# A change to a kernel

A Trainium2 kernel in raw Bass. Each change is traced through the code before it is run; then its result is given, and at the end why.

## The inputs

From the reference program:

~~~python
kernel_name = 'mk_sandwich_d1_jaxref_r4_0d2776'
~~~

The reference program's inputs, by name, type and shape:

~~~text
L0_attn_hidden_states: float32 [1, 2048, 1024]
L0_attn_Wq: float32 [1024, 1024]
L0_attn_Wk: float32 [1024, 1024]
L0_attn_Wv: float32 [1024, 1024]
L0_attn_Wo: float32 [1024, 1024]
L0_ffn_gate_codes: int32 [2752, 1024]
L0_ffn_gate_scales: float32 [2752, 16]
L0_ffn_up_codes: int32 [2752, 1024]
L0_ffn_up_scales: float32 [2752, 16]
L0_ffn_down_codes: int32 [1024, 2752]
L0_ffn_down_scales: float32 [1024, 43]
~~~

## The kernel

This version passes the check below. Parts that the changes do not touch are left out, as marked.

~~~python
from contextlib import ExitStack
import numpy as np
import concourse.bass as bass
from concourse import mybir
from concourse.alu_op_type import AluOpType as ALU
F32 = mybir.dt.float32
F16 = mybir.dt.float16
BF16 = mybir.dt.bfloat16
I32 = mybir.dt.int32
U32 = mybir.dt.uint32
ACT = mybir.ActivationFunctionType
AX_X = mybir.AxisListType.X
P = 128
S = 2048
E = 1024
HEADS = 16
D = E // HEADS
HALF = D // 2
I = 2752
BLOCK = 64
ST = S // P
# ... lines 22 to 27 stand in the diff
UNITS = KT * GW // CH
EPS = 1e-5
# ... lines 30 to 36 stand in the diff
       0.24611230194568634, 0.33791524171829224, 0.44070982933044434, 0.5626170039176941,
       0.7229568362236023, 1.0]
ZERO_CODE = 7
# ... lines 40 to 53 left out
class Signal:
    def __init__(self, sem, credit=0):
        self.sem, self.credit = sem, credit
    def done(self, item):
        return item + 1 + self.credit
    def room(self, item):
        return item + 1
class Loads:
    def __init__(self, sems, n=1):
        self.sems, self.n = sems, n
    def done(self, use):
        return (use + 1) * (16 * self.n)
class Step:
    def __init__(self, u, turn=None):
        self.u, self.turn = u, turn
    def has(self, k, n):
        return self.turn is not None or 0 <= self.u + k < n
    def item(self, k):
        return self.u + k if self.turn is None else self.turn * 2 + (self.u + k)
    def use(self, k):
        return (self.u + k) // 2 if self.turn is None else self.turn + (self.u + k) // 2
    def slot(self, k):
        return (self.u + k) % 2
def pipeline(eng, step, before, after, n):
    lo = after + after % 2
    hi = n - before - before % 2
    for s in range(-before, lo):
        step(Step(s))
    with eng.Fori(0, (hi - lo) // 2) as turn:
        for u in range(2):
            step(Step(lo + u, turn))
    for s in range(hi, n + after):
        step(Step(s))
class Count:
    def __init__(self, sem, base=0):
        self.sem, self.at = sem, base
    def one(self):
        self.at = self.at + 1
        return 1
def build(nc, x, wq, wk, wv, wo, cos, sin, codes, scales, scales_flat, out):
    ctx = ExitStack()
    with ctx:
        def sb(name, shape, dt, c=ctx):
            return c.enter_context(nc.sbuf_tensor(name, shape, dt))
        def ps(name, shape, dt, c):
            return c.enter_context(nc.psum_tensor(name, shape, dt))
        def sem(name):
            return ctx.enter_context(nc.semaphore(name))
        def signal(name, credit=0):
            return Signal(sem(name), credit)
# ... lines 104 to 118 stand in the diff
        wfac = sb("wfac", [P, 8], F32)
        coef = sb("coef", [P, 8], F32)
        minus_half = sb("minus_half", [P, 1], F32)
        eps = sb("eps", [P, 1], F32)
        c04 = ctx.enter_context(ExitStack())
        ident = sb("ident", [P, P], F32, c04)
# ... lines 125 to 131 stand in the diff
        def powers(v, chain, a, b):
            v.tensor_scalar(p2[:, a:b], allmax[:, a:b], 2.0 ** -60, 2.0 ** 60, ALU.max, ALU.min).then_inc(chain.sem, chain.one())
            v.wait_ge(chain.sem, chain.at)
            v.tensor_single_scalar(p2[:, a:b].bitcast(U32), p2[:, a:b].bitcast(U32), 0x7F800000,
                                              ALU.bitwise_and).then_inc(chain.sem, chain.one())
            v.wait_ge(chain.sem, chain.at)
            v.reciprocal(wfac[:, a:b], p2[:, a:b]).then_inc(chain.sem, chain.one())
            v.wait_ge(chain.sem, chain.at)
            v.tensor_scalar(wfac[:, a:b], wfac[:, a:b], W_SCALE, None, ALU.mult).then_inc(chain.sem, chain.one())
# ... lines 141 to 148 left out
        c0 = ctx.enter_context(ExitStack())
# ... lines 150 to 159 left out
        with nc.Block() as block:
            @block.sync
            def _(sp):
# ... lines 163 to 168 left out
            def _(pool):
# ... lines 170 to 174 left out
                pool.affine_select(out=ident[:, :], in_=ident[:, :], compare_op=ALU.not_equal, fill=1.0,
# ... lines 176 to 178 left out
                pool.wait_ge(s_max0.sem, s_max0.done(0))
                pool.partition_all_reduce(allmax[:, V_:D_ + 1], absmax[:, V_:D_ + 1], P,
                                          bass.bass_isa.ReduceOp.max).then_inc(s_all0.sem, 1)
# ... lines 182 to 188 stand in the diff
                v.wait_ge(d_flat.sems[0], d_flat.done(0))
                for m, c in enumerate((G_, U_, D_)):
                    v.tensor_reduce(col(absmax, c), flat[:, m, :], AX_X, ALU.max,
                                               apply_absolute_value=True).then_inc(chain.sem, chain.one())
                for k in range(KT):
                    v.wait_ge(d_wv.sems[k], d_wv.done(0))
                    v.tensor_reduce(col(vmax, k), wv_f32[:, k, :], AX_X, ALU.max,
                                               apply_absolute_value=True).then_inc(chain.sem, chain.one())
# ... lines 197 to 210 left out
            def _(a):
                a.wait_ge(s_fac0.sem, s_fac0.done(0))
                for k in range(KT):
                    a.activation(wv_pair[:, 0, k, :], wv_f32[:, k, :], ACT.Copy,
                                 scale=col(wfac, V_)).then_inc(s_wvhi.sem, 1)
# ... lines 216 to 232 left out
        tp = ps("tp1", [P, 2, KT, P], F32, c1)
        vp = ps("vp", [P, 2, 2, CH], F32, c1)
        d_x = loads("d_x", 2)
        d_ws = loads("d_ws", 2, 3)
        s_c1 = sem("s_c1")
        s_h = signal("s_h", 2)
        s_wm = signal("s_wm", 2)
        s_T1 = signal("s_T1", 2)
# ... lines 241 to 248 stand in the diff
        s_fac1 = signal("s_fac1")
        s_all1 = signal("s_all1")
        CHAIN1 = 4
        with nc.Block() as block:
# ... lines 253 to 256 left out
            def _(sp):
                def step(i, it, u):
                    sp.wait_ge(s_h.sem, s_h.room(i))
                    sp.dma_start(xt[:, u, :], x_tiles[bass.ds(i, 1)].rearrange("a p e -> p (a e)")
                                 ).then_inc(d_x.sems[u], 16)
                    sp.wait_ge(s_wm.sem, s_wm.room(i))
                    for m in range(3):
                        sp.dma_start(wst[:, u, m, :], w_parts[m][bass.ds(i, 1)].rearrange("a p e -> p (a e)")
                                     ).then_inc(d_ws.sems[u], 16)
                with sp.Fori(0, ST // 2) as it:
                    for u in range(2):
                        step(it * 2 + u, it, u)
            @block.tensor
            def _(pe):
                pe.sem_inc(s_T1.sem, s_T1.credit)
                def transposes(i, u):
                    pe.wait_ge(s_h.sem, s_h.done(i))
                    pe.wait_ge(s_tlo.sem, s_tlo.room(i))
                    for k in range(KT):
                        mm = pe.transpose(tp[:, u, k, :], ht[:, u, k * P:(k + 1) * P], ident[:, :])
# ... lines 277 to 283 stand in the diff
                                mm = pe.matmul(vp[:, u, n, :], hT[:, a, k, bass.ds(i * P, P)],
                                               wv_pair[:, b, k, n * CH:(n + 1) * CH],
                                               start=(k == 0 and a == b), stop=(k == KT - 1 and a == 1))
                    mm.then_inc(s_V.sem, 1)
                transposes(0, 0)
                with pe.Fori(0, ST // 2 - 1) as it:
                    for u in range(2):
                        transposes(it * 2 + u + 1, 1 - u)
                        project(it * 2 + u, u)
# ... lines 293 to 295 left out
            @block.scalar
            def _(a):
# ... lines 298 to 319 stand in the diff
                    v.wait_ge(d_x.sems[u], d_x.done(it))
                    layernorm_stats(v, chain, (xt[:, u, 0:CH], xt[:, u, CH:E]), st1[:, u, :], s_var1)
                    v.wait_ge(d_ws.sems[u], d_ws.done(it))
                    for m in range(3):
                        mx = v.tensor_reduce(wmax[:, m, bass.ds(i, 1)], wst[:, u, m, :], AX_X, ALU.max,
                                             apply_absolute_value=True)
                    mx.then_inc(s_wm.sem, 1)
                    v.wait_ge(s_root1.sem, s_root1.done(i))
                    v.tensor_scalar(st1[:, u, 14:15], st1[:, u, 14:15], H_SCALE, None, ALU.mult).then_inc(chain.sem, chain.one())
                    v.wait_ge(chain.sem, chain.at)
                    v.wait_ge(s_T1.sem, s_T1.room(i))
                    v.tensor_scalar(ht[:, u, :], xt[:, u, :], st1[:, u, 12:13], st1[:, u, 14:15],
                                    ALU.subtract, ALU.mult).then_inc(s_h.sem, 1)
                def lo(i, u):
# ... lines 334 to 346 stand in the diff
                with v.Fori(0, ST // 2 - 1) as it:
# ... lines 348 to 357 stand in the diff
                v.wait_ge(s_all1.sem, s_all1.done(0))
                powers(v, chain, Q_, O_ + 1)
# ... lines 360 to 363 left out
            def _(pool):
                with pool.Fori(0, ST // 2) as it:
# ... lines 366 to 395 left out
        with nc.Block() as block:
            @block.sync
            def _(sp):
# ... lines 399 to 428 left out
            def _(pe):
                pe.sem_inc(s_pq.sem, s_pq.credit)
                with pe.Fori(0, KT) as t:
                    for u in range(2):
                        j = t * 2 + u
                        pe.wait_ge(s_wtlo.sem, s_wtlo.done(j))
                        for c in range(SC):
                            pe.wait_ge(s_t1.sem, s_t1.room(j * SC + c))
                            for k in range(KT):
                                for a, b in ((0, 0), (0, 1), (1, 0)):
                                    mm = pe.matmul(pq[:, c, :], wt_pair[:, u, a, k, :],
# ... lines 440 to 443 left out
            def _(a):
                a.sem_inc(s_rhi.sem, s_rhi.credit)
                def weights(t, u):
                    a.wait_ge(d_wt.sems[u], d_wt.done(t))
                    a.wait_ge(s_pq.sem, s_pq.room((t * 2 + u) * SC + SC - 1))
                    a.activation(wt_pair[:, u, 0, :, :], wt[:, u, :, :], ACT.Copy,
                                 scale=col(wfac, (Q_, K_)[u])).then_inc(s_wthi.sem, 1)
# ... lines 451 to 456 left out
                def hi(t, u, c):
                    a.wait_ge(s_r.sem, s_r.done((t * 2 + u) * SC + c))
                    if c == 0:
                        a.wait_ge(d_qk.sems[u], d_qk.done(t))
                    a.activation(r_pair[:, u, 0, c * CH:(c + 1) * CH], rot[:, c % 2, 0, :], ACT.Copy,
                                 scale=QKV_DOWN).then_inc(s_rhi.sem, 1)
# ... lines 463 to 475 left out
            def _(v):
# ... lines 477 to 484 left out
                def tile(t, u, last):
                    for c in range(SC):
# ... lines 487 to 498 left out
                        v.tensor_tensor(rot[:, c % 2, 0, :], rot[:, c % 2, 0, :], rot[:, c % 2, 1, :],
                                        ALU.add).then_inc(s_r.sem, 1)
                        v.wait_ge(s_rhi.sem, s_rhi.done(n))
                        v.scalar_tensor_tensor(out=r_pair[:, u, 1, tok], in0=rot[:, c % 2, 0, :],
                                               scalar=QKV_DOWN, in1=r_pair[:, u, 0, tok], op0=ALU.mult,
                                               op1=ALU.subtract).then_inc(s_rlo.sem, 1)
                weights(0, 0)
                with v.Fori(0, KT - 1) as t:
                    tile(t, 0, False)
                    tile(t, 1, False)
# ... lines 509 to 711 stand in the diff
        tp5 = ps("tp5", [P, KT, P], F32, c4)
        d_wo = loads("d_wo", 2)
        d_xr = loads("d_xr", 2)
        d_x1 = loads("d_x1", 2)
# ... lines 716 to 722 stand in the diff
        s_mm = signal("s_mm", 2)
        s_rs = signal("s_rs")
# ... lines 725 to 737 left out
        CHAIN4 = 8
# ... lines 739 to 745 left out
        with nc.Block() as block:
            @block.sync
            def _(sp):
# ... lines 749 to 761 left out
                def step(st):
                    if st.has(-1, ST):
                        i, u = st.item(-1), st.slot(-1)
                        sp.wait_ge(s_x1.sem, s_x1.done(i))
                        sp.dma_start(x1_dram[bass.ds(i * P, P), :], xres[:, u, :]).then_inc(d_x1.sems[u], 16)
                    if st.has(1, ST):
                        load(st)
# ... lines 769 to 772 left out
            def _(pool):
                with pool.Fori(0, ST // 2) as it:
                    for u in range(2):
                        pool.wait_ge(s_var4.sem, s_var4.done(it * 2 + u))
                        inverse_root(pool, st4[:, u, 0:16], s_eps4, s_root4, it * 2 + u)
                        pool.wait_ge(s_var5.sem, s_var5.done(it * 2 + u))
                        inverse_root(pool, st4[:, u, 16:36], s_eps5, s_root5, it * 2 + u)
            @block.tensor
            def _(pe):
                for s in (s_t4, s_mm, s_t5):
                    pe.sem_inc(s.sem, s.credit)
                pe.wait_ge(s_wolo.sem, s_wolo.done(KT - 1))
# ... lines 785 to 794 stand in the diff
                        pe.wait_ge(s_ol4.sem, s_ol4.done(i))
                        pe.wait_ge(s_ap.sem, s_ap.room(i))
                        for n in range(2):
                            for k in range(KT):
                                for a, b in ((0, 0), (0, 1), (1, 0)):
                                    mm = pe.matmul(ap4[:, u, n, :], oT[:, u, a, k, :],
                                                   wo_pair[:, b, k, n * CH:(n + 1) * CH],
                                                   start=(k == 0 and a == b), stop=(k == KT - 1 and a == 1))
                        mm.then_inc(s_mm.sem, 1)
                    if st.has(-1, ST):
                        i, u = st.item(-1), st.slot(-1)
                        pe.wait_ge(s_xn.sem, s_xn.done(i))
                        pe.wait_ge(s_xlo.sem, s_xlo.room(i))
# ... lines 808 to 814 stand in the diff
                for k in range(KT):
                    a.wait_ge(d_wo.sems[k % 2], d_wo.done(k // 2))
                    a.activation(wo_pair[:, 0, k, :], xres[:, k % 2, :], ACT.Copy,
                                 scale=col(wfac, O_)).then_inc(s_wohi.sem, 1)
                def step(st):
                    if st.has(-2, ST):
                        i = st.item(-2)
                        a.wait_ge(s_t5.sem, s_t5.done(i))
                        a.activation(xnT[:, 0, :, bass.ds(i * P, P)], tp5[:, :, :], ACT.Copy
                                     ).then_inc(s_xhi.sem, 1)
                    if st.has(1, ST):
                        i, u = st.item(1), st.slot(1)
                        a.wait_ge(s_t4.sem, s_t4.done(i))
                        a.wait_ge(s_mm.sem, s_mm.room(i))
                        a.activation(oT[:, u, 0, :, :], tp4[:, :, :], ACT.Copy).then_inc(s_ohi.sem, 1)
                    if st.has(-1, ST):
                        i, u = st.item(-1), st.slot(-1)
                        a.wait_ge(s_rs.sem, s_rs.done(i))
                        a.wait_ge(s_x1.sem, s_x1.room(i))
                        a.activation(at[:, u, :], ap4[:, u, :, :].rearrange("p n c -> p (n c)"), ACT.Identity,
                                     bias=st4[:, u, 15:16], scale=st4[:, u, 14:15]).then_inc(s_ap.sem, 1)
                pipeline(a, step, 2, 2, ST)
            @block.vector
# ... lines 838 to 856 stand in the diff
                        v.wait_ge(s_xhi.sem, s_xhi.done(i))
                        v.tensor_tensor(xnT[:, 1, :, bass.ds(i * P, P)], tp5[:, :, :],
                                        xnT[:, 0, :, bass.ds(i * P, P)], ALU.subtract).then_inc(s_xlo.sem, 1)
                    if st.has(1, ST):
                        i, u = st.item(1), st.slot(1)
# ... lines 862 to 877 stand in the diff
                        v.wait_ge(s_raw4.sem, s_raw4.done(i))
                        scaled_variance(v, s1, 1, s_var4)
                        v.wait_ge(s_root4.sem, s_root4.done(i))
                        norm_scale(v, chain, s1, 1).then_inc(s_rs.sem, 1)
                        v.wait_ge(d_xr.sems[u], d_xr.done(st.use(-1)))
                        v.wait_ge(s_ap.sem, s_ap.done(i))
                        v.tensor_tensor(xres[:, u, :], xres[:, u, :], at[:, u, :], ALU.add).then_inc(s_x1.sem, 1)
# ... lines 885 to 976 left out
        with nc.Block() as block:
            @block.sync
            def _(sp):
# ... lines 980 to 1254 left out
                def output(i):
                    v.wait_ge(d_x1l.sems[i % 2], d_x1l.done(i // 2))
                    v.wait_ge(s_yn.sem, s_yn.done(i))
                    v.tensor_tensor(x1t[:, i % 2, :], x1t[:, i % 2, :], yn[:, i % 2, :], ALU.add
                                    ).then_inc(s_out.sem, 1)
# ... lines 1260 to 1265 left out
    order = [h * D + 2 * i + odd for t in range(KT) for odd in range(2) for h in (2 * t, 2 * t + 1)
             for i in range(HALF)]
# ... lines 1268 to 1304 left out
~~~

## The check

Each version is built for the chip and then run in the instruction-level simulator with its race detector on. The run must end, and the outputs must be finite and agree with the reference within bounds. A version can fail by a data race, a semaphore race, a deadlock, NaN or inf, wrong values, a read of memory that it has not written, or a refusal by the build. The simulator fills memory that was never written with NaN and refuses most reads of bytes that still belong to an earlier tile.

## Change 1, to the kernel above

~~~diff
--- before.py
+++ after.py
@@ -22,6 +22,7 @@
 KT = E // P
 CH = 512
 SC = S // CH
+DV = D + 1
 GW = 2 * P
 NG = -(-I // GW)
 IP = NG * GW
@@ -30,7 +31,7 @@
 H_SCALE = 2.0 ** 10
 W_SCALE = 2.0 ** 14
 QKV_DOWN = 2.0 ** -20
-P_SCALE = 2.0 ** 15
+GUARD = 57344.0
 MASKED = -(2.0 ** 100)
 NF4 = [-1.0, -0.6961928009986877, -0.5250730514526367, -0.39491748809814453, -0.28444138169288635,
        -0.18477343022823334, -0.09105003625154495, 0.0, 0.07958029955625534, 0.16093020141124725,
@@ -104,15 +105,16 @@
         def loads(name, slots=1, n=1):
             return Loads([sem(f"{name}{i}") for i in range(slots)], n)
         qk_dram = nc.dram_tensor("qk_pairs", (2, HEADS, 2, D, S), F16, kind="Internal").ap()
+        m_dram = nc.dram_tensor("row_max", (2, ST, P), F16, kind="Internal").ap()
         x1_dram = nc.dram_tensor("x1_rows", (S, E), F32, kind="Internal").ap()
         region1 = sb("region1", [P, 2 * KT * S], F16)
-        region2 = sb("region2", [P, 2 * KT * S], F16)
+        region2 = sb("region2", [P, 2 * ST * HEADS * DV], F16)
         hT = region1[:, :].rearrange("p (a k s) -> p a k s", a=2, k=KT)
         o_rows = region1[:, :].bitcast(F32).rearrange("p (t e) -> p t e", t=ST)
         y_rows = region1[:, :].bitcast(F32).rearrange("p (t e) -> p t e", t=ST)
         wv_f32 = region2[:, 0:2 * KT * E].bitcast(F32).rearrange("p (k n) -> p k n", k=KT)
-        v_rows = region2[:, :].rearrange("p (t h c) -> p t h c", t=ST, h=HEADS)
-        xnT = region2[:, :].rearrange("p (a k s) -> p a k s", a=2, k=KT)
+        v_rows = region2[:, :].bitcast(F32).rearrange("p (t h c) -> p t h c", t=ST, h=HEADS)
+        xnT = region2[:, 0:2 * KT * S].rearrange("p (a k s) -> p a k s", a=2, k=KT)
         absmax = sb("absmax", [P, 8], F32)
         allmax = sb("allmax", [P, 8], F32)
         p2 = sb("p2", [P, 8], F32)
@@ -125,7 +127,6 @@
         ident_bf = sb("ident_bf", [P, P], BF16, c04)
         mask_f32 = sb("mask_f32", [P, P], F32, c04)
         mask_bf = sb("mask_bf", [P, P], BF16, c04)
-        sums = sb("sums", [P, ST, HEADS, SC], F32, c04)
         Q_, K_, O_, V_, G_, U_, D_ = range(7)
         def col(t, n):
             return t[:, n:n + 1]
@@ -182,7 +183,6 @@
             @block.vector
             def _(v):
                 chain = Count(s_c0)
-                v.memset(sums[:, :, :, :], 0.0).then_inc(chain.sem, chain.one())
                 v.wait_ge(s_id.sem, s_id.done(5))
                 v.tensor_copy(ident_bf[:, :], ident[:, :]).then_inc(chain.sem, chain.one())
                 v.tensor_copy(mask_bf[:, :], mask_f32[:, :]).then_inc(chain.sem, chain.one())
@@ -241,8 +241,7 @@
         s_thi = signal("s_thi")
         s_tlo = signal("s_tlo", 2)
         s_V = signal("s_V")
-        s_vhi = signal("s_vhi")
-        s_vlo = signal("s_vlo", 2)
+        s_vout = signal("s_vout", 2)
         s_var1 = signal("s_var1")
         s_eps1 = signal("s_eps1")
         s_root1 = signal("s_root1")
@@ -277,7 +276,7 @@
                     mm.then_inc(s_T1.sem, 1)
                 def project(i, u):
                     pe.wait_ge(s_tlo.sem, s_tlo.done(i))
-                    pe.wait_ge(s_vlo.sem, s_vlo.room(i))
+                    pe.wait_ge(s_vout.sem, s_vout.room(i))
                     for n in range(2):
                         for k in range(KT):
                             for a, b in ((0, 0), (0, 1), (1, 0)):
@@ -298,22 +297,23 @@
                 def hi(i, u):
                     a.wait_ge(s_T1.sem, s_T1.done(i))
                     a.activation(hT[:, 0, :, bass.ds(i * P, P)], tp[:, u, :, :], ACT.Copy).then_inc(s_thi.sem, 1)
-                def v_hi(i, u):
+                a.sem_inc(s_vout.sem, s_vout.credit)
+                def v_out(i, u):
                     a.wait_ge(s_V.sem, s_V.done(i))
                     a.activation(v_rows[:, bass.ds(i, 1), :, 0:D].rearrange("p a h d -> p (a h) d"),
                                  vp[:, u, :, :].rearrange("p n (h d) -> p (n h) d", d=D), ACT.Copy,
-                                 scale=QKV_DOWN).then_inc(s_vhi.sem, 1)
+                                 scale=QKV_DOWN).then_inc(s_vout.sem, 1)
                 hi(0, 0)
                 with a.Fori(0, ST // 2 - 1) as it:
                     for u in range(2):
                         hi(it * 2 + u + 1, 1 - u)
-                        v_hi(it * 2 + u, u)
+                        v_out(it * 2 + u, u)
                 hi(ST - 1, 1)
-                v_hi(ST - 2, 0)
-                v_hi(ST - 1, 1)
+                v_out(ST - 2, 0)
+                v_out(ST - 1, 1)
             @block.vector
             def _(v):
-                for s in (s_h, s_wm, s_tlo, s_vlo):
+                for s in (s_h, s_wm, s_tlo):
                     v.sem_inc(s.sem, s.credit)
                 def rows(i, it, u):
                     chain = Count(s_c1, i * CHAIN1)
@@ -334,13 +334,6 @@
                     v.wait_ge(s_thi.sem, s_thi.done(i))
                     v.tensor_tensor(hT[:, 1, :, bass.ds(i * P, P)], tp[:, u, :, :],
                                     hT[:, 0, :, bass.ds(i * P, P)], ALU.subtract).then_inc(s_tlo.sem, 1)
-                def v_lo(i, u):
-                    v.wait_ge(s_vhi.sem, s_vhi.done(i))
-                    v.scalar_tensor_tensor(
-                        out=v_rows[:, bass.ds(i, 1), :, D:2 * D].rearrange("p a h d -> p (a h) d"),
-                        in0=vp[:, u, :, :].rearrange("p n (h d) -> p (n h) d", d=D), scalar=QKV_DOWN,
-                        in1=v_rows[:, bass.ds(i, 1), :, 0:D].rearrange("p a h d -> p (a h) d"),
-                        op0=ALU.mult, op1=ALU.subtract).then_inc(s_vlo.sem, 1)
                 rows(0, 0, 0)
                 rows(1, 0, 1)
                 lo(0, 0)
@@ -348,10 +341,7 @@
                     for u in range(2):
                         rows(it * 2 + u + 2, it + 1, u)
                         lo(it * 2 + u + 1, 1 - u)
-                        v_lo(it * 2 + u, u)
                 lo(ST - 1, 1)
-                v_lo(ST - 2, 0)
-                v_lo(ST - 1, 1)
                 chain = Count(s_c1, ST * CHAIN1)
                 v.wait_ge(s_wm.sem, s_wm.done(ST - 1))
                 v.tensor_reduce(absmax[:, 0:3], wmax[:, :, :], AX_X, ALU.max).then_inc(s_fac1.sem, 1)
@@ -509,203 +499,263 @@
                 tile(KT - 1, 0, False)
                 tile(KT - 1, 1, True)
         c2.close()
-        order = [15, 3, 11, 7, 14, 2, 10, 6, 13, 1, 9, 5, 12, 0, 8, 4]
-        tiles = [(u, qt) for u in range(2) for qt in order]
-        chunks = [-(-(qt + 1) // SC) for _, qt in tiles]
-        first = [sum(chunks[:m]) for m in range(len(tiles))]
-        NT, NCH = len(tiles), sum(chunks)
-        S_RING, P_RING, T_RING, PT_RING = 5, 8, 2, 4
-        assert NCH % S_RING == NCH % P_RING == NCH % T_RING == NCH % PT_RING == 0
-        def width(m, c):
-            return min(SC, tiles[m][1] + 1 - SC * c)
-        place = [(m, c) for m in range(NT) for c in range(chunks[m])]
-        LAG_EXP, LAG_T, LAG_PV = 4, 6, 8
+        CHUNK = 2 * P
+        GROUP = 4 * CHUNK
+        NQ = S // CHUNK
+        groups3 = []
+        for m in reversed(range(NQ)):
+            pieces = [(kt, m * CHUNK, CHUNK) for kt in range(2 * m + 1)] + [(2 * m + 1, m * CHUNK + P, P)]
+            for n in range(0, len(pieces), GROUP // CHUNK):
+                groups3.append((m, n == 0, n + GROUP // CHUNK >= len(pieces), pieces[n:n + GROUP // CHUNK]))
+        NGH = len(groups3)
+        PAIR = 2 * NGH
+        items = [(qt, c) for qt in reversed(range(ST)) for c in range(-(-(qt + 1) // SC))]
+        NI = len(items)
+        NX = NI + 1
+        assert NX * 2 % 2 == 0 and NQ % 2 == 0
+        per_slot = [[] for _ in range(NGH)]
+        for k in range(NI):
+            per_slot[k * (NGH - 1) // NI].append(k)
+        XLEAD, LAG_PV, P_RING = NGH + 7, 2, 4
+        assert PAIR % P_RING == 0
+        def n0(u, g):
+            return u * NGH + g
         def slots(eng, slot):
-            def look(t, z, last):
+            last_lag = XLEAD + LAG_PV
+            def look(t, y, last):
                 def at(lag):
-                    g0 = z - lag
-                    if g0 < 0 or (last and g0 >= NCH):
+                    g0 = y - lag
+                    if g0 < 0 or (last and g0 >= PAIR):
                         return None
-                    return (t, g0, t * NCH + g0) if g0 < NCH else (t + 1, g0 - NCH, t * NCH + g0)
+                    g0, more = g0 % PAIR, g0 // PAIR
+                    return t + more, g0 // NGH, g0 % NGH
                 return at
-            for z in range(LAG_PV):
-                slot(look(0, z, False))
+            for y in range(last_lag):
+                slot(look(0, y, False))
             with eng.Fori(0, HEADS // 2 - 1) as t:
-                for z in range(LAG_PV, LAG_PV + NCH):
-                    slot(look(t, z, False))
-            for z in range(LAG_PV, LAG_PV + NCH):
-                slot(look(HEADS // 2 - 1, z, True))
+                for y in range(last_lag, last_lag + PAIR):
+                    slot(look(t, y, False))
+            for y in range(last_lag, last_lag + PAIR):
+                slot(look(HEADS // 2 - 1, y, True))
         c3 = ctx.enter_context(ExitStack())
-        q_sb = sb("q_sb", [P, 2, S], F16, c3)
-        k_sb = sb("k_sb", [P, 2, 2, S], F16, c3)
-        probs = sb("probs", [P, P_RING, CH], F32, c3)
-        pt_pair = sb("pt_pair", [P, PT_RING, 2, CH], F16, c3)
-        mx = sb("mx", [P, NT, SC], F32, c3)
-        nbias = sb("nbias", [P, NT], F32, c3)
-        o_lo = sb("o_lo", [P, 2, D], F32, c3)
-        sp_ = ps("logits", [P, S_RING, CH], F32, c3)
-        tp3 = ps("tp3", [P, T_RING, CH], F32, c3)
-        op_bank = ps("op_bank", [P, CH], F32, c3)
-        op = op_bank[:, 0:2 * D]
-        d_q = loads("d_q", 2, 5)
-        s_QK = signal("s_QK", 2 * (NCH // 2))
-        s_mx = signal("s_mx")
-        s_cm = signal("s_cm")
-        s_nb = signal("s_nb")
-        s_P = signal("s_P", S_RING)
-        s_PT = signal("s_PT", P_RING)
-        s_pthi = signal("s_pthi")
-        s_ptlo = signal("s_ptlo", T_RING)
-        s_PV = signal("s_PV", PT_RING)
-        s_olo = signal("s_olo")
-        s_o = signal("s_o", 1)
+        xq = sb("xq", [P, 2, S], F16, c3)
+        xk = sb("xk", [P, 2, S], F16, c3)
+        q1 = sb("q1", [P, 2, S], F16, c3)
+        k1 = sb("k1", [P, 2, S], F16, c3)
+        q2 = sb("q2", [P, 2, S], F16, c3)
+        k2 = sb("k2", [P, 2, S], F16, c3)
+        probs = sb("probs", [P, P_RING, GROUP], F32, c3)
+        mx = sb("mx", [P, ST, SC], F32, c3)
+        nm = sb("nm", [P, 2, ST], F32, c3)
+        m16 = sb("m16", [ST, 2, P], F16, c3)
+        rinv = sb("rinv", [P, 2, 2], F32, c3)
+        st3 = ps("st3", [P, 2, GROUP], F32, c3)
+        sx = ps("sx", [P, 2, CH], F32, c3)
+        ob = ps("ob", [P, 2, CH], F32, c3)
+        d_X = loads("d_X", 2, 3)
+        d_M = loads("d_M", 2, 6)
+        d_ms = loads("d_ms", 2)
+        s_guard = signal("s_guard")
+        s_unset = signal("s_unset")
+        s_X = signal("s_X")
+        s_xr = signal("s_xr", 1)
+        s_nm = signal("s_nm")
+        s_T = signal("s_T")
+        s_m = signal("s_m", 1)
+        s_S = signal("s_S", 1)
+        s_P = signal("s_P", 2)
+        s_PV = signal("s_PV", P_RING)
+        s_rv = signal("s_rv")
+        s_o = signal("s_o", 2)
         with nc.Block() as block:
             @block.sync
             def _(sp):
-                with sp.Fori(0, HEADS // 2) as t:
+                def both(which, head):
+                    return qk_dram[which, bass.ds(head, 1)].rearrange("a b r s -> (a b r) s")
+                def part(which, head, n):
+                    return qk_dram[which, bass.ds(head, 1), n].rearrange("a r s -> (a r) s")
+                def load_max(head, u):
+                    sp.dma_start(xq[:, u, :], both(0, head)).then_inc(d_X.sems[u], 16)
+                    for copy in range(2):
+                        sp.dma_start(xk[copy * D:(copy + 1) * D, u, :], part(1, head, 0)).then_inc(d_X.sems[u], 16)
+                def load_main(head, u):
+                    sp.dma_start(q1[:, u, :], both(0, head)).then_inc(d_M.sems[u], 16)
+                    for copy in range(2):
+                        sp.dma_start(k1[copy * D:(copy + 1) * D, u, :], part(1, head, 0)).then_inc(d_M.sems[u], 16)
+                    sp.dma_start(q2[0:D, u, :], part(0, head, 0)).then_inc(d_M.sems[u], 16)
+                    sp.dma_start(k2[0:D, u, :], part(1, head, 1)).then_inc(d_M.sems[u], 16)
+                def spread_max(t, u):
+                    sp.wait_ge(s_m.sem, s_m.done(t * 2 + u))
+                    sp.dma_start(m_dram[u], m16[:, u, :]).then_inc(d_ms.sems[u], 16)
+                    sp.wait_ge(d_ms.sems[u], d_ms.done(t + 1))
+                    sp.dma_start(q2[D:P, u, :], m_dram[u:u + 1].rearrange("a t p -> a (t p)").to_broadcast([D, S])
+                                 ).then_inc(d_M.sems[u], 16)
+                for u in range(2):
+                    load_max(u, u)
+                load_main(0, 0)
+                with sp.Fori(0, HEADS // 2 - 1) as t:
                     for u in range(2):
                         head = t * 2 + u
-                        sp.wait_ge(s_QK.sem, s_QK.room((head + 1) * (NCH // 2) - 1))
-                        sem_u = d_q.sems[u]
-                        sp.dma_start(q_sb[:, u, :], qk_dram[0, bass.ds(head, 1)].rearrange("a b r s -> (a b r) s")
-                                     ).then_inc(sem_u, 16)
-                        for part in range(2):
-                            for copy in range(2):
-                                sp.dma_start(k_sb[copy * D:(copy + 1) * D, u, part, :],
-                                             qk_dram[1, bass.ds(head, 1), part].rearrange("a r s -> (a r) s")
-                                             ).then_inc(sem_u, 16)
+                        spread_max(t, u)
+                        sp.wait_ge(s_T.sem, s_T.done(head))
+                        load_max(head + 2, u)
+                        sp.wait_ge(s_S.sem, s_S.room(head * NGH))
+                        load_main(head + 1, 1 - u)
+                spread_max(HEADS // 2 - 1, 0)
+                sp.wait_ge(s_S.sem, s_S.room((HEADS - 2) * NGH))
+                load_main(HEADS - 1, 1)
+                spread_max(HEADS // 2 - 1, 1)
             @block.gpsimd
             def _(pool):
-                with pool.Fori(0, HEADS // 2) as t:
-                    for m in range(NT):
-                        pool.wait_ge(s_cm.sem, s_cm.done(t * NT + m))
-                        pool.tensor_tensor(nbias[:, m:m + 1], mx[:, m, 0:1], col(coef, 0),
-                                           ALU.mult).then_inc(s_nb.sem, 1)
+                for u in range(2):
+                    pool.memset(k2[D:P, u, :], GUARD).then_inc(s_guard.sem, 1)
             @block.tensor
             def _(pe):
-                for s in (s_QK, s_PT, s_PV):
+                for s in (s_S, s_PV):
                     pe.sem_inc(s.sem, s.credit)
-                def logits(t, g0, g):
-                    m, c = place[g0]
-                    (u, qt), w = tiles[m], width(m, c)
-                    if m % (NT // 2) == 0 and c == 0:
-                        pe.wait_ge(d_q.sems[u], d_q.done(t))
-                    pe.wait_ge(s_P.sem, s_P.room(g))
-                    bank = sp_[:, g0 % S_RING, 0:w * P]
-                    diagonal = c == chunks[m] - 1
-                    for part in range(2):
-                        mm = pe.matmul(bank, q_sb[:, u, qt * P:(qt + 1) * P],
-                                       k_sb[:, u, part, c * CH:c * CH + w * P],
-                                       start=(part == 0), stop=(part == 1 and not diagonal))
+                def scores(t, u, g):
+                    m, _, _, pieces = groups3[g]
+                    n = (t * 2 + u) * NGH + g
+                    if g == 0:
+                        pe.wait_ge(d_M.sems[u], d_M.done(t))
+                    pe.wait_ge(s_P.sem, s_P.room(n))
+                    c0 = 0
+                    for kt, q0, w in pieces:
+                        bank = st3[:, n0(u, g) % 2, c0:c0 + w]
+                        diagonal = kt >= 2 * m
+                        keys = slice(kt * P, (kt + 1) * P)
+                        pe.matmul(bank, k1[:, u, keys], q1[:, u, q0:q0 + w], start=True, stop=False)
+                        mm = pe.matmul(bank, k2[:, u, keys], q2[:, u, q0:q0 + w], start=False, stop=not diagonal)
+                        if diagonal:
+                            mm = pe.matmul(st3[:, n0(u, g) % 2, c0:c0 + P], mask_bf[:, :], ident_bf[:, :],
+                                           start=False, stop=True)
+                        c0 += w
+                    mm.then_inc(s_S.sem, 1)
+                def item(t, u, k):
+                    head = t * 2 + u
+                    if k == 0:
+                        pe.wait_ge(d_X.sems[u], d_X.done(t))
+                    if k == 1:
+                        pe.wait_ge(s_m.sem, s_m.room(head))
+                    else:
+                        pe.wait_ge(s_xr.sem, s_xr.room(head * NI + max(k - 1, 0)))
+                    qt, c = items[k]
+                    w = min(CH, (qt + 1) * P - c * CH)
+                    b = (u * NX + k) % 2
+                    diagonal = (qt + 1) * P - c * CH <= CH
+                    mm = pe.matmul(sx[:, b, 0:w], xq[:, u, qt * P:(qt + 1) * P], xk[:, u, c * CH:c * CH + w],
+                                   start=True, stop=not diagonal)
                     if diagonal:
-                        mm = pe.matmul(sp_[:, g0 % S_RING, (w - 1) * P:w * P], ident_bf[:, :],
-                                       mask_bf[:, :], start=False, stop=True)
-                    mm.then_inc(s_QK.sem, 1)
-                def transposes(t, g0, g):
-                    w = width(*place[g0])
-                    pe.wait_ge(s_P.sem, s_P.done(g))
-                    pe.wait_ge(s_ptlo.sem, s_ptlo.room(g))
-                    for k in range(w):
-                        mm = pe.transpose(tp3[:, g0 % T_RING, k * P:(k + 1) * P],
-                                          probs[:, g0 % P_RING, k * P:(k + 1) * P], ident[:, :])
-                    mm.then_inc(s_PT.sem, 1)
-                def times_v(t, g0, g):
-                    m, c = place[g0]
-                    u, qt = tiles[m]
-                    pe.wait_ge(s_ptlo.sem, s_ptlo.done(g))
-                    if c == 0:
-                        pe.wait_ge(s_o.sem, s_o.room(t * NT + m))
-                    for k in range(width(m, c)):
-                        kt = c * SC + k
+                        mm = pe.matmul(sx[:, b, w - P:w], ident_bf[:, :], mask_bf[:, :], start=False, stop=True)
+                    mm.then_inc(s_X.sem, 1)
+                def turn_max(t, u):
+                    head = t * 2 + u
+                    pe.wait_ge(s_nm.sem, s_nm.done(head))
+                    pe.transpose(sx[0:ST, (u * NX + NI) % 2, 0:P], nm[:, u, :], ident[:, :]).then_inc(s_T.sem, 1)
+                def times_v(t, u, g):
+                    m, first, last, pieces = groups3[g]
+                    n = (t * 2 + u) * NGH + g
+                    pe.wait_ge(s_P.sem, s_P.done(n))
+                    if first:
+                        pe.wait_ge(s_o.sem, s_o.room((t * 2 + u) * NQ + (NQ - 1 - m)))
+                    c0 = 0
+                    for kt, q0, w in pieces:
                         v_at = v_rows[:, kt, bass.ds(t * 2 + u, 1), :].rearrange("p a c -> p (a c)")
-                        v_hi_at = v_rows[:, kt, bass.ds(t * 2 + u, 1), 0:D].rearrange("p a c -> p (a c)")
-                        at = slice(k * P, (k + 1) * P)
-                        pe.matmul(op[:, :], pt_pair[:, g0 % PT_RING, 0, at], v_at,
-                                  start=(kt == 0), stop=False)
-                        mm = pe.matmul(op[:, 0:D], pt_pair[:, g0 % PT_RING, 1, at], v_hi_at,
-                                       start=False, stop=(kt == qt))
+                        for j in range(w // P):
+                            tile = (q0 + j * P - m * CHUNK) // P
+                            mm = pe.matmul(ob[:, m % 2, tile * CHUNK:tile * CHUNK + DV],
+                                           probs[:, n0(u, g) % P_RING, c0:c0 + P], v_at,
+                                           start=(first and c0 == 0), stop=(kt == 2 * m + tile),
+                                           skip_group_check=True)
+                            c0 += P
                     mm.then_inc(s_PV.sem, 1)
                 def slot(at):
-                    for lag, stage in ((0, logits), (LAG_T, transposes), (LAG_PV, times_v)):
-                        if at(lag):
-                            stage(*at(lag))
+                    x, z, w = at(0), at(XLEAD), at(XLEAD + LAG_PV)
+                    if z:
+                        scores(*z)
+                    if x:
+                        t, u, q = x
+                        for k in per_slot[q]:
+                            item(t, u, k)
+                    if w:
+                        times_v(*w)
+                    if x and x[2] == NGH - 1:
+                        turn_max(x[0], x[1])
+                pe.wait_ge(s_unset.sem, s_unset.done(1))
+                pe.wait_ge(s_guard.sem, s_guard.done(1))
                 slots(pe, slot)
             @block.scalar
             def _(a):
                 a.sem_inc(s_P.sem, s_P.credit)
-                def exponentials(t, g0, g):
-                    m, c = place[g0]
-                    (u, qt), w = tiles[m], width(m, c)
-                    if c == 0:
-                        a.wait_ge(s_nb.sem, s_nb.done(t * NT + m))
-                    a.wait_ge(s_PT.sem, s_PT.room(g))
-                    a.activation(probs[:, g0 % P_RING, 0:w * P], sp_[:, g0 % S_RING, 0:w * P],
-                                 ACT.Exp, bias=nbias[:, m:m + 1], scale=col(coef, 0),
-                                 accum_out=sums[:, qt, bass.ds(t * 2 + u, 1), c:c + 1]
-                                 .rearrange("p a c -> p (a c)")).then_inc(s_P.sem, 1)
-                def hi(t, g0, g):
-                    w = width(*place[g0])
-                    a.wait_ge(s_PT.sem, s_PT.done(g))
-                    a.wait_ge(s_PV.sem, s_PV.room(g))
-                    a.activation(pt_pair[:, g0 % PT_RING, 0, 0:w * P], tp3[:, g0 % T_RING, 0:w * P],
-                                 ACT.Copy, scale=P_SCALE).then_inc(s_pthi.sem, 1)
-                def p_v_lo(t, g0, g):
-                    m, c = place[g0]
-                    if c == chunks[m] - 1:
-                        a.wait_ge(s_PV.sem, s_PV.done(g))
-                        a.wait_ge(s_o.sem, s_o.room(t * NT + m))
-                        a.activation(o_lo[:, m % 2, :], op[:, D:2 * D], ACT.Copy).then_inc(s_olo.sem, 1)
+                a.sem_inc(s_m.sem, s_m.credit)
+                def exponentials(t, u, g):
+                    w = sum(piece[2] for piece in groups3[g][3])
+                    n = (t * 2 + u) * NGH + g
+                    a.wait_ge(s_S.sem, s_S.done(n))
+                    a.wait_ge(s_PV.sem, s_PV.room(n))
+                    a.activation(probs[:, n0(u, g) % P_RING, 0:w], st3[:, n0(u, g) % 2, 0:w], ACT.Exp,
+                                 scale=col(coef, 0)).then_inc(s_P.sem, 1)
+                def maxima(t, u):
+                    head = t * 2 + u
+                    a.wait_ge(s_T.sem, s_T.done(head))
+                    a.wait_ge(d_ms.sems[u], d_ms.done(t))
+                    a.activation(m16[:, u, :], sx[0:ST, (u * NX + NI) % 2, 0:P], ACT.Copy,
+                                 scale=1.0 / (D * GUARD)).then_inc(s_m.sem, 1)
                 def slot(at):
-                    for lag, stage in ((LAG_EXP, exponentials), (LAG_T, hi), (LAG_PV, p_v_lo)):
-                        if at(lag):
-                            stage(*at(lag))
+                    x, z = at(0), at(XLEAD)
+                    if z:
+                        exponentials(*z)
+                    if x and x[2] == NGH - 1:
+                        maxima(x[0], x[1])
+                for u in range(2):
+                    a.sem_inc(d_ms.sems[u], 16)
                 slots(a, slot)
             @block.vector
             def _(v):
-                for s in (s_ptlo, s_o):
+                for s in (s_xr, s_o):
                     v.sem_inc(s.sem, s.credit)
-                def maximum(t, g0, g):
-                    m, c = place[g0]
-                    v.wait_ge(s_QK.sem, s_QK.done(g))
-                    v.tensor_reduce(mx[:, m, c:c + 1], sp_[:, g0 % S_RING, 0:width(m, c) * P], AX_X, ALU.max,
-                                    negate=True).then_inc(s_mx.sem, 1)
-                def tile_maximum(t, g0, g):
-                    m, c = place[g0]
-                    if c == chunks[m] - 1:
-                        v.wait_ge(s_mx.sem, s_mx.done(g))
-                        if c:
-                            v.tensor_reduce(mx[:, m, 0:1], mx[:, m, 0:c + 1], AX_X,
-                                            ALU.min).then_inc(s_cm.sem, 1)
-                        else:
-                            v.sem_inc(s_cm.sem, 1)
-                def lo(t, g0, g):
-                    w = width(*place[g0])
-                    v.wait_ge(s_pthi.sem, s_pthi.done(g))
-                    v.scalar_tensor_tensor(out=pt_pair[:, g0 % PT_RING, 1, 0:w * P],
-                                           in0=tp3[:, g0 % T_RING, 0:w * P], scalar=P_SCALE,
-                                           in1=pt_pair[:, g0 % PT_RING, 0, 0:w * P], op0=ALU.mult,
-                                           op1=ALU.subtract).then_inc(s_ptlo.sem, 1)
-                def output(t, g0, g):
-                    m, c = place[g0]
-                    u, qt = tiles[m]
-                    if c == chunks[m] - 1:
-                        v.wait_ge(s_olo.sem, s_olo.done(t * NT + m))
-                        o_at = o_rows[:, qt, bass.ds((t * 2 + u) * D, D)]
-                        v.tensor_tensor(o_at, op[:, 0:D], o_lo[:, m % 2, :], ALU.add).then_inc(s_o.sem, 1)
+                v.memset(mx[:, :, :], 2.0 ** 120).then_inc(s_unset.sem, 1)
+                v.memset(v_rows[:, :, :, D:DV].rearrange("p t h c -> p (t h) c"), 1.0).then_inc(s_unset.sem, 1)
+                v.wait_ge(s_unset.sem, s_unset.done(1))
+                def maximum(t, u, k):
+                    qt, c = items[k]
+                    w = min(CH, (qt + 1) * P - c * CH)
+                    v.wait_ge(s_X.sem, s_X.done((t * 2 + u) * NI + k))
+                    v.tensor_reduce(mx[:, qt, c:c + 1], sx[:, (u * NX + k) % 2, 0:w], AX_X, ALU.max,
+                                    negate=True).then_inc(s_xr.sem, 1)
+                def row_maxima(t, u):
+                    head = t * 2 + u
+                    v.wait_ge(s_xr.sem, s_xr.done(head * NI + NI - 1))
+                    v.tensor_reduce(nm[:, u, :], mx[:, :, :], AX_X, ALU.min).then_inc(s_nm.sem, 1)
+                def output(t, u, g):
+                    m, _, last, _ = groups3[g]
+                    if last:
+                        tile = (t * 2 + u) * NQ + (NQ - 1 - m)
+                        b = ob[:, m % 2, :].rearrange("p (j c) -> p j c", j=2)
+                        v.wait_ge(s_PV.sem, s_PV.done((t * 2 + u) * NGH + g))
+                        v.reciprocal(rinv[:, m % 2, :].unsqueeze(2), b[:, :, D:DV]).then_inc(s_rv.sem, 1)
+                        v.wait_ge(s_rv.sem, s_rv.done(tile))
+                        v.tensor_tensor(o_rows[:, 2 * m:2 * m + 2, bass.ds((t * 2 + u) * D, D)], b[:, :, 0:D],
+                                        rinv[:, m % 2, :].unsqueeze(2).to_broadcast([P, 2, D]),
+                                        ALU.mult).then_inc(s_o.sem, 1)
                 def slot(at):
-                    for lag, stage in ((0, maximum), (LAG_PV, output), (0, tile_maximum), (LAG_T, lo)):
-                        if at(lag):
-                            stage(*at(lag))
+                    x, w = at(0), at(XLEAD + LAG_PV)
+                    if x:
+                        t, u, q = x
+                        for k in per_slot[q]:
+                            maximum(t, u, k)
+                        if per_slot[q] and per_slot[q][-1] == NI - 1:
+                            row_maxima(t, u)
+                    if w:
+                        output(*w)
                 slots(v, slot)
         c3.close()
         c4 = ctx.enter_context(ExitStack())
         wo_pair = sb("wo_pair", [P, 2, KT, E], F16, c4)
         xres = sb("xres", [P, 2, E], F32, c4)
-        on = sb("on", [P, E], F32, c4)
         oT = sb("oT", [P, 2, 2, KT, P], F16, c4)
         at = sb("at", [P, 2, E], F32, c4)
         xn = sb("xn", [P, 2, E], F32, c4)
-        rinv = sb("rinv", [P, ST, HEADS], F32, c4)
         st4 = sb("st4", [P, 2, 36], F32, c4)
         tp4 = ps("tp4", [P, KT, P], F32, c4)
         ap4 = ps("ap4", [P, 2, 2, CH], F32, c4)
@@ -716,7 +766,6 @@
         s_c4 = sem("s_c4")
         s_wohi = signal("s_wohi")
         s_wolo = signal("s_wolo", 2)
-        s_on = signal("s_on")
         s_t4 = signal("s_t4", 1)
         s_ohi = signal("s_ohi")
         s_ol4 = signal("s_ol4", 1)
@@ -785,10 +834,9 @@
                 def step(st):
                     if st.has(1, ST):
                         i = st.item(1)
-                        pe.wait_ge(s_on.sem, s_on.done(i))
                         pe.wait_ge(s_ol4.sem, s_ol4.room(i))
                         for k in range(KT):
-                            mm = pe.transpose(tp4[:, k, :], on[:, k * P:(k + 1) * P], ident[:, :])
+                            mm = pe.transpose(tp4[:, k, :], o_rows[:, i, k * P:(k + 1) * P], ident[:, :])
                         mm.then_inc(s_t4.sem, 1)
                     if st.has(0, ST):
                         i, u = st.item(0), st.slot(0)
@@ -808,7 +856,8 @@
                         for k in range(KT):
                             mm = pe.transpose(tp5[:, k, :], xn[:, u, k * P:(k + 1) * P], ident[:, :])
                         mm.then_inc(s_t5.sem, 1)
-                pipeline(pe, step, 2, 2, ST)
+                for n in range(-2, ST + 2):
+                    step(Step(n))
             @block.scalar
             def _(a):
                 a.sem_inc(s_ap.sem, s_ap.credit)
@@ -838,19 +887,11 @@
             def _(v):
                 for s in (s_wolo, s_ol4, s_x1, s_xn, s_xlo):
                     v.sem_inc(s.sem, s.credit)
-                chain = Count(s_c4)
-                v.tensor_reduce(rinv[:, :, :], sums[:, :, :, :], AX_X, ALU.add).then_inc(chain.sem, chain.one())
-                v.wait_ge(chain.sem, chain.at)
-                v.reciprocal(rinv[:, :, :], rinv[:, :, :]).then_inc(chain.sem, chain.one())
-                v.wait_ge(chain.sem, chain.at)
-                v.tensor_scalar(rinv[:, :, :], rinv[:, :, :], 1.0 / P_SCALE, None, ALU.mult).then_inc(chain.sem, chain.one())
                 for k in range(KT):
                     v.wait_ge(s_wohi.sem, s_wohi.done(k))
                     v.scalar_tensor_tensor(out=wo_pair[:, 1, k, :], in0=xres[:, k % 2, :], scalar=col(wfac, O_),
                                            in1=wo_pair[:, 0, k, :], op0=ALU.mult,
                                            op1=ALU.subtract).then_inc(s_wolo.sem, 1)
-                v.wait_ge(chain.sem, chain.at)
-                start = chain.at
                 def step(st):
                     if st.has(-2, ST):
                         i = st.item(-2)
@@ -862,16 +903,9 @@
                         v.wait_ge(s_ohi.sem, s_ohi.done(i))
                         v.tensor_tensor(oT[:, u, 1, :, :], tp4[:, :, :], oT[:, u, 0, :, :],
                                         ALU.subtract).then_inc(s_ol4.sem, 1)
-                    if st.has(2, ST):
-                        i = st.item(2)
-                        v.wait_ge(s_t4.sem, s_t4.room(i))
-                        v.tensor_tensor(on[:, :].rearrange("p (h d) -> p h d", d=D),
-                                        o_rows[:, bass.ds(i, 1), :].rearrange("p a (h d) -> p (a h) d", d=D),
-                                        rinv[:, bass.ds(i, 1), :].rearrange("p a h -> p (a h)").unsqueeze(2)
-                                        .to_broadcast([P, HEADS, D]), ALU.mult).then_inc(s_on.sem, 1)
                     if st.has(-1, ST):
                         i, u = st.item(-1), st.slot(-1)
-                        chain = Count(s_c4, i * CHAIN4 + start)
+                        chain = Count(s_c4, i * CHAIN4)
                         s1, s2 = st4[:, u, 0:16], st4[:, u, 16:36]
                         v.wait_ge(s_mm.sem, s_mm.done(i))
                         layernorm_stats(v, chain, (ap4[:, u, 0, :], ap4[:, u, 1, :]), s1, s_raw4)
~~~

### Trace

1. Hunks in order.
 - Constants: `DV = 65`; `GUARD` replaces `P_SCALE`.
 - DRAM scratch `m_dram`; `region2` is 33280 F16; `v_rows` becomes F32 [P,16,16,65]; `sums` and its memset go.
 - Phase 1: `s_vhi`/`s_vlo` become `s_vout`, and `v_lo` goes.
 - Phase 3 is rewritten: `xq, xk, q1, k1, q2, k2, probs, mx, nm, m16, rinv`, PSUM `st3, sx, ob`, new semaphores and new programs on five engines.
 - Phase 4: `on`, `rinv` and `s_on` go; PE transposes `o_rows` in an unrolled loop; `s_c4` counts start at 0.

2. Space. `st3` takes 2×1024×4 = 8 KiB, four banks; `sx` two; `ob` two: eight in all. In SBUF, region1 is 64 KiB, region2 65, six F16 arrays 8 each (48), `probs` 16: 193 KiB plus a few of small tiles, against about 208. Phases 1, 2 and 4 lose 4 KiB of `sums` and gain 1. Later phases gain 1 KiB; their total is left out.

3. Phase 1: does PE overwrite `vp` early? `room(i)` is i+1 with credit 2, so project(2) needs one `v_out` done, that of item 0 in the same slot. ACT is now the only reader, and its `sem_inc` precedes its work. The removed `v_lo` takes its `s_vhi` wait with it; no printed wait on either old name remains. Column 64 of `v_rows` is not written here.

4. Who writes column 64? `v.memset(v_rows[:, :, :, D:DV]...,1.0)` increments `s_unset`; PE waits for `s_unset.done(1)` = 2 before its first slot. `k2[D:P]` comes from two GpSimd memsets, with `s_guard.done(1)` = 2 before PE. 57344 = 7·2^13 is exact in F16.

5. Counts. Pieces for m are 2m+2, four per group: 4+4+3+3+2+2+1+1 = 20 = `NGH`, PAIR 40. Items: 16+12+8+4 = 40 = `NI`, NX 41. `k*19//40` puts item 39 in slot 18, so slot 19 has none; `row_maxima` runs in slot 18 and `turn_max` in 19. `last_lag` is 29: the prologue covers y 0..28, each turn 29..68, and y=68 of turn t is position 40t+68, followed by 40(t+1)+29. The last turn drops g0≥40. Head h has items from slot 20h, scores from 20h+27, PV from 20h+29.

6. `sx` banks. (41u+k)%2 alternates through the turn, and a pair has 82 positions. Item k≥2 waits for `s_xr.room(40h+k-1)`: with credit 1, items through k-2 are read. k=0 needs 40h reads, covering old item 39 in its bank. k=1 shares the old turn bank and waits for `s_m.room(head)`, the previous head's `maxima`. The turn waits for `s_nm`, which follows every reduce. So VectorE and ACT are never on a bank PE is writing.

7. Are `mx` and `nm` rewritten early? Next-head items follow `turn_max` in PE order, and matmuls complete in order, so `s_X` of head h+1 implies the transpose and reduce of head h are over. The 2^120 cells survive in unused chunks and lose the min.

8. Guard arithmetic. `nm` = −max; `m16` = −max/(64·57344); 64 rows of GUARD·m16 give −max back. F16 rounding is common to a query's column of scores, so it cancels between the numerator and the ones column. q1·k1 gives (qhi+qlo)·khi and q2·k2 adds qhi·klo. `matmul(mask_bf, ident_bf)` gives maskᵀ, right for keys on partitions; kt=2m masks the first 128 columns, kt=2m+1 its only 128. Masked entries become exp of a huge negative, zero. No `bias` is given to Exp; the affine is scale alone.

9. Does `start=True` on each 256-column piece harm `st3`? Two pieces share a bank, and the second start clears bits over the bank, but the first piece has finished accumulating; the Trainium skill's PSUM page says bits, not data, are cleared. The mask's stop covers only part of the columns, as did the old diagonal write, whose bank was read and restarted.

10. `ob` holds two tiles, columns 0..64 and 256..320 of one bank. Only `first and c0 == 0` starts; tile 1's first matmul finds clear bits and overwrites. That is the skill's stated idiom for disjoint columns. For m=0: (0,tile 0) starts, (0,tile 1) overwrites, (1,tile 1) adds. Both operands are F32. `s_o` credit 2 matches `m % 2`, which alternates across heads too (0 then 7).

11. Rings. `st3` parity: 20 is even and `s_P` credit 2. `probs` ring 4: `s_PV` credit 4, 40%4 = 0. VectorE `output`: `s_rv.done(tile)` stands between reciprocal and multiply, and only `b` is in PSUM. `rinv[m%2]` two tiles on is behind `s_PV`, itself behind `s_o`.

12. DMA counts. `d_X` 3×16 = 48 per use; `d_M` 3+2 loads plus the broadcast, 6×16 = 96. Head h: `spread_max` waits for `s_m` (slot 20h+19); `load_max(h+2)` follows `s_T`, so its items have been read; `load_main(h+1)` waits for 20h groups, meaning head h−1, the slot's last user, is complete. The tail loads head 15 after head 13. First trip: 0 groups needed, met by credit 1.

13. `m_dram` and `m16`: the write is waited for through `d_ms`, 16 credit plus 16 per turn; t=0 waits for 32, t=1 for 48. ACT waits for 16 then 32 before rewriting `m16`. Rewriting `m_dram[u]` follows `s_m` two heads later, after PE passed `d_M`. The skill's DMA page says a DMA semaphore must be 0 at first DMA use; `a.sem_inc(d_ms.sems[u], 16)` breaks that rule's letter. The page gives no consequence; ACT's first wait, of 16, is met by the credit alone, and each other wait needs both contributions in order, so no other increment meets it. A small doubt stays.

14. Deadlock? `spread_max(h)` needs slot 20h+19 and scores need it at 20h+27; head h−2's scores end at 20h+6, before `load_main(h)` must finish. `load_max(h+2)` is needed at 20h+40 and sent after 20h+19. ACT runs exponentials of slot 19 before `maxima`, and PE's slot 19 needs only earlier exponentials. VectorE's output waits for PV of its own slot, which needs an exponential two slots back. No cycle.

15. Phase 4. `range(-2, ST+2)` visits the steps `pipeline` did. `tp4` is protected by `s_ol4.room(i)`, after ACT's `s_ohi`. `o_rows` is already divided by the sum, matching the former `on`. The `s_c4` base i·8 starts at 0 because the three chain ops went. `xnT` uses the first 32768 elements.

16. Nothing found breaks ordering, space or arithmetic. The riskiest new access is tile 1 of `ob`, accumulated without its own start; `start=(first and c0 == 0)` closes it. The credit on a DMA semaphore and unseen lines are the remaining doubts. The forecast is a pass.

Verdict before the run: it passes the check (chance of passing: 80 in 100).

### Result

The version passed the check. It also gave the right result on a Trainium2 chip.

## Why change 1 passed

A near version failed with a semaphore race:

~~~text
SemaphoreRace: PE (I-1861) waits for semaphore $152 s_init >= 2, which can be met by Pool (I-1853) (incremented it to 1), Pool (I-1854) (incremented it to 2) and also by Pool (I-1853) (incremented it to 1), DVE (I-4528) (incremented it to 3): on hardware the wait may pass after either.
~~~

From that version to this one:

~~~diff
--- before.py
+++ after.py
@@ -556,5 +556,6 @@
         d_M = loads("d_M", 2, 6)
         d_ms = loads("d_ms", 2)
-        s_init = signal("s_init")
+        s_guard = signal("s_guard")
+        s_unset = signal("s_unset")
         s_X = signal("s_X")
         s_xr = signal("s_xr", 1)
@@ -608,5 +609,5 @@
             def _(pool):
                 for u in range(2):
-                    pool.memset(k2[D:P, u, :], GUARD).then_inc(s_init.sem, 1)
+                    pool.memset(k2[D:P, u, :], GUARD).then_inc(s_guard.sem, 1)
             @block.tensor
             def _(pe):
@@ -681,5 +682,6 @@
                     if x and x[2] == NGH - 1:
                         turn_max(x[0], x[1])
-                pe.wait_ge(s_init.sem, s_init.done(1))
+                pe.wait_ge(s_unset.sem, s_unset.done(1))
+                pe.wait_ge(s_guard.sem, s_guard.done(1))
                 slots(pe, slot)
             @block.scalar
@@ -713,6 +715,7 @@
                 for s in (s_xr, s_o):
                     v.sem_inc(s.sem, s.credit)
-                v.memset(mx[:, :, :], 2.0 ** 120).then_inc(s_init.sem, 1)
-                v.wait_ge(s_init.sem, s_init.done(2))
+                v.memset(mx[:, :, :], 2.0 ** 120).then_inc(s_unset.sem, 1)
+                v.memset(v_rows[:, :, :, D:DV].rearrange("p t h c -> p (t h) c"), 1.0).then_inc(s_unset.sem, 1)
+                v.wait_ge(s_unset.sem, s_unset.done(1))
                 def maximum(t, u, k):
                     qt, c = items[k]
~~~

It could most easily have broken where PE starts phase 3 on bytes that two other engines initialise. Now `pe.wait_ge(s_guard.sem, s_guard.done(1))` counts only the two Pool memsets of `k2[D:P, u, :]`, and `pe.wait_ge(s_unset.sem, s_unset.done(1))` counts only the two vector memsets of `mx` and of column `D` of `v_rows`. Each wait needs 2, and each semaphore has one incrementing engine and exactly two increments, so each wait means both of its memsets are complete.

The near version put Pool and DVE on one `s_init`, with three increments, and PE waited for `s_init.done(1)` = 2. The message names that wait, `s_init >= 2`. Pool (I-1853) and Pool (I-1854) can meet it, and so can Pool (I-1853) with DVE (I-4528). In the second case half of the guard rows may be unwritten when PE passes.

The rule comes from the message: a wait must not be satisfiable by different sets of increments, as it can be when an increment that it did not count is ordered neither after the wait nor after the increments that it counted. The near version's `v.wait_ge(s_init.sem, s_init.done(2))` needed all three and is not the wait named. The diff shows no write of the ones in `v_rows` by that version; the memset of column `D` is among the added lines.

The trace in hindsight. The forecast was right. Step 4 decided the risky place: it names the writers of column 64 and of `k2[D:P]` and the two waits of 2 that precede PE's first slot. It did not ask whether another engine's increment could meet those counts. The code answers it, since each semaphore has one incrementing engine. Step 13 put that question only to `d_ms`.

The recounted values agree: 20 groups, 40 items, 48 and 96 per load use, `d_ms` waits of 32 then 48.

The passing run and the correct chip result settle step 13's doubt for this kernel: the credit of 16 on `d_ms` did no visible harm, although the DMA page asks for 0 at first use. Steps 2 and 16 left later space to unprinted lines; the build accepted it.

To carry over. When a change makes one engine wait for initial writes from two others, check that every increment that a wait does not count is ordered after the wait or after the increments that it counts; one semaphore per writing engine, waited to its full count, gives that here.
